# A change to a kernel

A Trainium2 kernel in raw Bass. Each change is traced through the code before it is run; then its result is given, and at the end why.

## The inputs

From the reference program:

~~~python
kernel_name = 'mk_adaln_attn_ffn_d2_seqx_r4_0f3c48'
~~~

The reference program's inputs, by name, type and shape:

~~~text
x: float32 [4, 512, 512]
fside_BxSxS_0: float32 [4, 512, 512]
cond_512: float32 [4, 128]
L0_cond_w: float32 [512]
L0_cond_u: float32 [512]
L0_attn_Wq: float32 [512, 512]
L0_attn_Wk: float32 [512, 512]
L0_attn_Wv: float32 [512, 512]
L0_attn_Wo: float32 [512, 512]
L0_attn_bo: float32 [512]
L0_cond2_w: float32 [512]
L0_cond2_u: float32 [512]
L0_ffn_rg_w: float32 [16, 512]
L0_ffn_ru_w: float32 [16, 512]
L0_ffn_extra_scale: float32 [16]
L0_ffn_extra_bias: float32 [16]
L0_ffn_Wg: float32 [16, 352, 512]
L0_ffn_Wu: float32 [16, 352, 512]
L0_ffn_Wd: float32 [16, 512, 352]
L0_ffn_Sg: float32 [704, 512]
L0_ffn_Su: float32 [704, 512]
L0_ffn_Sd: float32 [512, 704]
L1_cond_w: float32 [512]
L1_cond_u: float32 [512]
L1_attn_conv_w: float32 [512, 1, 4]
L1_attn_conv_b: float32 [512]
L1_attn_xproj_w: float32 [160, 512]
L1_attn_dtproj_w: float32 [512, 128]
L1_attn_dtproj_b: float32 [512]
L1_attn_A_log: float32 [512, 16]
L1_attn_D_skip: float32 [512]
L1_cond2_w: float32 [512]
L1_cond2_u: float32 [512]
L1_ffn_conv_w: float32 [512, 2]
L1_ffn_Wq: float32 [512, 256]
L1_ffn_Wk: float32 [512, 256]
L1_ffn_Wv: float32 [512, 512]
L1_ffn_Wg: float32 [512, 512]
L1_ffn_router_w: float32 [16, 32, 2]
L1_ffn_Wout: float32 [512, 512]
~~~

## The kernel

This version passes the check below. Parts that the changes do not touch are left out, as marked.

~~~python
from contextlib import ExitStack
import concourse.bass as bass
from concourse import mybir
F32 = mybir.dt.float32
I32 = mybir.dt.int32
U32 = mybir.dt.uint32
BF16 = mybir.dt.bfloat16
ALU = mybir.AluOpType
ACT = mybir.ActivationFunctionType
AX = mybir.AxisListType
ZERO = 1
P = 128
NB = 4
T = 512
C = 512
NC = C // P
NT = T // P
NK = NB * NC
NLAYER = 4
HEADS = 16
# ... lines 21 to 25 left out
EPS = 1e-5
E = 16
TOPK = 4
I = 352
# ... lines 30 to 33 left out
WBUF = 3
# ... lines 35 to 41 left out
        self.eng, self.sem, self.base, self.n = eng, sem, 0, 0
# ... lines 43 to 46 left out
    def sync(self):
        self.eng.wait_ge(self.sem, ZERO + self.base + self.n)
# ... lines 49 to 55 left out
def build(nc, io):
    ctx = ExitStack()
    with ctx:
        fresh = []
        def sem(name, stack=None):
            fresh.append((stack or ctx).enter_context(nc.semaphore(name)))
            return fresh[-1]
# ... lines 63 to 67 left out
                def _(sp):
                    for s in fresh:
                        sp.sem_inc(s, ZERO)
            fresh.clear()
        def sb(name, shape, dt=F32, stack=None):
            return (stack or ctx).enter_context(nc.sbuf_tensor(name, shape, dt))
# ... lines 74 to 78 left out
                def _(sp):
                    for s in held:
                        sp.sem_clear(s)
            stack.close()
        X = sb("X", [P, NK * T])
# ... lines 84 to 92 left out
        G_dram = nc.dram_tensor("G_scratch", [NLAYER * NK, P, T], F32, kind="Internal").ap()
# ... lines 94 to 125 left out
        def wkv_vector(dve, m, s, lk, own, euv_here=False, direct=False):
# ... lines 127 to 217 left out
                def _(pool):
                    pool.memset(ones[:], 1.0).then_inc(c_pool, 1)
                    pool.memset(ident[:], 0.0).then_inc(c_pool, 1)
                    pool.wait_ge(c_pool, ZERO + 2)
                    pool.affine_select(out=ident[:], in_=ident[:], compare_op=ALU.not_equal, fill=1.0, base=0,
                                       pattern=[[-1, P]], channel_multiplier=1).then_inc(c_pool, 1)
                    with pool.Fori(0, FIRST // 2) as i:
                        for s in range(2):
                            wkv_gpsimd(pool, i, s)
                @block.tensor
                def _(pe):
                    pe.wait_ge(c_pool, ZERO + 1)
                    pe.wait_ge(c_in, ZERO + 48)
                    pe.matmul(psum[0][:, 0:NB], ones[:], condT[:], start=True, stop=True).then_inc(c_pe, 1)
                @block.scalar
                def _(act):
                    act.wait_ge(c_pe, ZERO + 1)
                    act.activation(tf[:], psum[0][:, 0:NB], ACT.Sigmoid).then_inc(c_act, 1)
                    act.activation(ew[:], wst[:], ACT.Exp).then_inc(c_act, 1)
                    act.wait_ge(c_act, ZERO + 2)
                    act.activation(dcy[:], ew[:], ACT.Exp, scale=-1.0).then_inc(c_act, 1)
                    with act.Fori(0, FIRST // 2) as i:
                        for s in range(2):
                            wkv_scalar(act, i, s)
# ... lines 242 to 277 left out
        attention(nc, io, {**locals(), "sem": stage_sem, "pair": lambda n: [stage_sem(n + "0"), stage_sem(n + "1")]})
# ... lines 279 to 282 left out
def attention(nc, io, g):
    sb, sem, pair, X, ident, psum, G_dram = (g[k] for k in ("sb", "sem", "pair", "X", "ident", "psum", "G_dram"))
    wk_own, banks = g["wk_own"], g["banks"]
    ps_s, ps_t, ps_p, ps_c = psum[0:4], psum[4:6], psum[6], psum[7]
# ... lines 287 to 290 left out
    BUNCH = [[(0, 1, 2, 3)], [(0, 1), (2, 3)], [(0,), (1,), (2,), (3,)], [(0,), (1,), (2,), (3,)]]
# ... lines 292 to 303 left out
    def projected(x):
        b, s = x // ROW, x % ROW
        kind, row, part = [("q", b, 1), ("k", b, 1), ("o", b - 1, 0), ("o", b - 1, 1), ("o", b - 1, 2), ("o", b - 1, 3),
# ... lines 307 to 320 left out
    with ExitStack() as st:
        g["wkv_buffers"](st, "a")
        zeros = sb("zeros", [P, C], stack=st)
        wq, wk, wv, wo = (sb(f"at_w{n}", [P, NC, C], stack=st) for n in "qkvo")
# ... lines 325 to 337 left out
        rb = sb("rb", [P, T], stack=st)
# ... lines 339 to 363 left out
        with nc.Block() as block:
# ... lines 365 to 399 left out
            def _(pool):
                pool.memset(mask[:], 0.0).then_inc(a_mask, 1)
                pool.memset(zeros[:], 0.0).then_inc(a_mask, 1)
                pool.wait_ge(a_mask, ZERO + 2)
                pool.affine_select(out=mask[:], in_=mask[:], compare_op=ALU.is_ge, fill=MASKED, base=0,
                                   pattern=[[-1, P]], channel_multiplier=1).then_inc(a_mask, 1)
                for j in range(TILES):
                    g["wkv_gpsimd"](pool, *tile_at(j)[:2])
            @block.tensor
            def _(pe):
                def product(kind, b, part, out):
                    rc = r[b % 2]
# ... lines 412 to 417 left out
                def project(x):
                    kind, b, part = projected(x)
                    n = use_no[kind, b, part]
                    if n:
                        pe.wait_ge(a_pf, ZERO + n)
                    else:
                        pe.wait_ge(a_hf, ZERO + 1)
                    if kind == "o":
                        if b == 0 and part == 0:
                            pe.wait_ge(a_w[3], ZERO + 16)
                        pe.wait_ge(a_cn, ZERO + b * NHG + NHG)
                    else:
                        pe.wait_ge(a_r, ZERO + b + 1)
                    product(kind, b, part, ps_p[:]).then_inc(a_pr, 1)
# ... lines 432 to 472 left out
                def context(x):
                    grp, qt = x // NT, x % NT
                    b, hg = grp // NHG, grp % NHG
                    last = len(BUNCH[qt]) - 1
# ... lines 477 to 520 left out
            def _(act):
# ... lines 522 to 524 left out
                def evict(x):
                    kind, b, part = projected(x)
                    if kind == "o":
                        return
                    act.wait_ge(a_pr, ZERO + use_no[kind, b, part] + 1)
                    grp = b * NHG + part
                    if kind == "q":
                        act.activation(qT[grp % 2][:], ps_p[:], ACT.Copy, scale=float(DH) ** -0.5).then_inc(a_pf, 1)
                    elif kind == "k":
                        act.activation(kT[grp % 2][:], ps_p[:], ACT.Copy).then_inc(a_pf, 1)
                    else:
                        act.wait_ge(a_pv, ZERO + (b - 1) * ROW)
                        act.activation(v[b % 2][:, part, :], ps_p[:], ACT.Copy).then_inc(a_pf, 1)
# ... lines 538 to 549 left out
                def sigmoid(b):
                    if b >= 2:
                        act.wait_ge(a_pr, ZERO + use_no["k", b - 2, NHG - 1] + 1)
                    act.activation(r[b % 2][:].rearrange("p c t -> p (c t)"), X[:, b * NC * T:(b + 1) * NC * T],
                                   ACT.Sigmoid).then_inc(a_sig, 1)
# ... lines 555 to 565 left out
                def turned(x):
                    for i, heads in enumerate(BUNCH[x % NT]):
                        q, w = turn_no[x, i], slot_no[x, i]
                        if w >= RING:
                            act.wait_ge(a_pv, ZERO + slot_step[w - RING] + 1)
                        act.wait_ge(a_t, ZERO + q + 1)
                        n = len(heads) * (x % NT + 1) * P
                        act.activation(probT[w % RING][:, 0:n], ps_t[q % 2][:, 0:n], ACT.Copy).then_inc(a_te, 1)
# ... lines 574 to 599 left out
            def _(dve):
                own = Steps(dve, wk_own)
                own.n = FIRST * g["WKV_OWN"]
                def gated(b):
                    dve.wait_ge(a_g, ZERO + b * 16 + 16)
                    dve.wait_ge(a_sig, ZERO + b + 1)
                    rc = r[b % 2][:].rearrange("p c t -> p (c t)")
# ... lines 607 to 642 left out
                def add(b, m, bank):
                    xk = X[:, (b * NC + m) * T:(b * NC + m + 1) * T]
                    return dve.scalar_tensor_tensor(xk, bank, bo[:, m:m + 1], xk, ALU.add, ALU.add)
# ... lines 646 to 681 left out
def experts(nc, io, g):
    sb, sem, pair, X, ident, psum, G_dram = (g[k] for k in ("sb", "sem", "pair", "X", "ident", "psum", "G_dram"))
# ... lines 684 to 686 left out
    with ExitStack() as keep:
# ... lines 688 to 713 left out
        with ExitStack() as st:
# ... lines 715 to 726 left out
            before = sb("before", [P, P], stack=st)
# ... lines 728 to 743 left out
            with nc.Block() as block:
                @block.sync
                def _(sp):
# ... lines 747 to 758 left out
                    sp.dma_start(ebias[:], io["ebias"].to_broadcast([P, E])).then_inc(m_in, 16)
                    sp.dma_start(escale[:], io["escale"].to_broadcast([P, E])).then_inc(m_in, 16)
# ... lines 761 to 850 left out
                def _(act):
                    for b in range(NB):
                        if b >= 2:
                            act.wait_ge(m_r, ZERO + b - 1)
                        act.activation(sig[b % 2][:], X[:, b * NC * T:(b + 1) * NC * T], ACT.Sigmoid).then_inc(m_sig, 1)
                    def shared(b, copies):
                        for j, (_, n) in enumerate(SJ):
                            p, m = j % 2, b * (NSJ // 2) + j // 2
                            act.wait_ge(s_gu[p], ZERO + m + 1)
                            act.activation(ssl[p][0:n, :], ps_g[p][0:n, :], ACT.Silu).then_inc(s_sl[p], 1)
                            if copies:
                                act.activation(suu[p][0:n, :], ps_u[p][0:n, :], ACT.Copy).then_inc(s_sl[p], 1)
                    shared(0, True)
                    for t in range(TT):
                        p = t % 2
                        act.wait_ge(m_t[p], ZERO + t // 2 + 1)
                        act.activation(rtok[:, t, :], ps_t[p][:], ACT.Copy).then_inc(m_te[p], 1)
# ... lines 868 to 876 left out
                def _(dve):
# ... lines 878 to 903 left out
                    dve.tensor_tensor(S["s"], S["t0"], over_e(rt1["m"]), ALU.subtract).then_inc(m_d, 1)
# ... lines 905 to 970 left out
        GW, DW = NC * I, len(IJ) * C
        with ExitStack() as st:
            g["wkv_buffers"](st, "b")
            wg = sb("wg", [P, WBUF * GW], stack=st)
# ... lines 975 to 986 left out
            with nc.Block() as block:
                @block.sync
                def _(sp):
                    def load(n, m, q):
                        sp.wait_ge(b_tx[q % 2], ZERO + m)
                        sp.dma_start(xg[q][:], Xe[bass.ds(n * P, P)]).then_inc(b_x[q], 16)
# ... lines 993 to 1020 left out
                    for p in range(2):
                        sp.wait_ge(b_st[p], ZERO + 16 * NBLK // 2)
                        sp.wait_ge(g["wk_store"][p], ZERO + 16 * 2 * NK)
                @block.gpsimd
                def _(pool):
                    def load(e, s, first=False):
# ... lines 1027 to 1048 left out
                def _(pe):
# ... lines 1050 to 1056 left out
                    def gate(n, m, p, par):
# ... lines 1058 to 1107 left out
                def _(act):
# ... lines 1109 to 1112 left out
                    def evict_y(n, m, p):
                        act.wait_ge(b_y, ZERO + n + 1)
                        act.wait_ge(b_st[p], ZERO + m * 16)
                        act.activation(ys[p][:], ps_y[:], ACT.Copy).then_inc(b_ye, 1)
                    def body(i, tiles, first=False, last=False):
                        for q in range(UN):
                            n, m, p = i * UN + q, i * 2 + q // 2, q % 2
                            act.wait_ge(b_gate[p], ZERO + m + 1)
                            act.activation(sl[p][:], ps_g[p][:, 0:I], ACT.Silu).then_inc(b_sl[p], 1)
# ... lines 1122 to 1171 left out
def state_space(nc, io, g):
    sb, sem, pair, X, ident, psum, G_dram = (g[k] for k in ("sb", "sem", "pair", "X", "ident", "psum", "G_dram"))
    C_dram = nc.dram_tensor("C_scratch", [NS, T], F32, kind="Internal").ap()
    RING = 4
    TAPS = 4
# ... lines 1177 to 1198 left out
    SCALED = 2
    quarter = [slice(q * 32, q * 32 + 32) for q in range(P // 32)]
    v_in, v_c, v_sig, v_r, v_wf, v_cst, v_du, v_dl, v_a, v_dg = (
        sem(n) for n in ("v_in", "v_c", "v_sig", "v_r", "v_wf", "v_cst", "v_du", "v_dl", "v_a", "v_dg"))
# ... lines 1203 to 1212 left out
    with ExitStack() as st:
# ... lines 1214 to 1229 left out
        taps = sb("v_taps", [P, NC, TAPS], stack=st)
# ... lines 1231 to 1241 left out
        with nc.Block() as block:
            @block.sync
            def _(sp):
                sp.dma_start(taps[:], io["taps"]).then_inc(v_in, 16)
                sp.dma_start(cvec[:], io["cvec"]).then_inc(v_in, 16)
                sp.dma_start(xw[:], io["xprojT"].rearrange("(c p) n -> p c n", p=P)).then_inc(v_in, 16)
                sp.dma_start(dw[:], io["dtprojT"]).then_inc(v_in, 16)
                sp.dma_start(alog[:], io["alog"]).then_inc(v_in, 16)
# ... lines 1250 to 1267 left out
            def _(pool):
# ... lines 1269 to 1281 left out
                halves = [slice(0, NC // 2), slice(NC // 2, NC)]
                def delta_of(b):
                    pool.wait_ge(v_wf, ZERO + use_no["dl", b, NC - 1] + 1)
                    pool.wait_ge(v_ln, ZERO + b + 1)
                    for part in halves:
                        ins = pool.tensor_tensor(delta[b % 2][:, part, :], relu[:, part, :], delta[b % 2][:, part, :], ALU.add)
                    ins.then_inc(v_dl, 1)
                def product(b):
                    pool.wait_ge(v_dl, ZERO + b + 1)
                    for part in halves:
                        ins = pool.tensor_tensor(du[:, part, :], delta[b % 2][:, part, :], u[b][:, part, :], ALU.mult)
                    ins.then_inc(v_du, 1)
# ... lines 1294 to 1298 left out
                for m in range(ALL):
# ... lines 1300 to 1303 left out
                    for half in range(2):
                        two = slice(half * 2, half * 2 + 2)
                        pool.wait_ge(v_h, ZERO + m * NC + half * 2 + 2)
# ... lines 1307 to 1316 left out
            def _(pe):
# ... lines 1318 to 1332 left out
                def convolve(b, c):
                    pe.wait_ge(v_r, ZERO + b + 1)
                    for j in range(TAPS):
                        for r in range(NC):
                            mm = pe.matmul(ps_w[quarter[r], :], diag[quarter[c], r, j, :],
                                           R[quarter[c], b * NC + r, j:j + T], start=j == 0, stop=j == TAPS - 1)
                    return mm
                def project_dt(b):
                    pe.wait_ge(v_wf, ZERO + use_no["cv", b, NC - 1] + 1)
# ... lines 1342 to 1439 left out
            def _(act):
                def sigmoid(b):
                    act.wait_ge(d_x, ZERO + (b + 1) * NT)
                    if b:
                        act.wait_ge(v_r, ZERO + b)
                    act.activation(sig[:].rearrange("p c t -> p (c t)"), X[:, b * NC * T:(b + 1) * NC * T], ACT.Sigmoid
                                   ).then_inc(v_sig, 1)
# ... lines 1447 to 1450 left out
                def softplus(b, c):
# ... lines 1452 to 1455 left out
                    act.activation(d, ps_w[:], ACT.Abs, bias=cvec[:, 1, c:c + 1]).then_inc(v_soft, 1)
                    act.activation(relu[:, c, :], ps_w[:], ACT.Relu, bias=cvec[:, 1, c:c + 1]).then_inc(v_wf, 1)
                    act.wait_ge(v_soft, ZERO + i * 2 + 1)
                    act.activation(d, d, ACT.Exp, scale=-1.0).then_inc(v_soft, 1)
                def logarithm(b):
                    act.wait_ge(v_soft, ZERO + (b + 1) * NC * 2)
                    act.activation(delta[b % 2][:], delta[b % 2][:], ACT.Ln, bias=1.0).then_inc(v_ln, 1)
# ... lines 1463 to 1488 left out
                def row(b):
                    act.wait_ge(v_wf, ZERO + use_no["du", b, NT - 1] + 1)
                    for n in range(NS):
# ... lines 1492 to 1494 left out
                        for tt in range(SCALED):
                            act.activation(scaled[m % 2][:, tt, :], duT[b % 2][:, tt, :], ACT.Copy,
                                           scale=bT[b % 2][:, tt, n:n + 1])
                        for tt in range(SCALED, NT):
                            ins = act.activation(bd[m % 2][:, tt - SCALED, :], ident[:], ACT.Copy,
                                                 scale=bT[b % 2][:, tt, n:n + 1])
                        ins.then_inc(v_bd, 1)
# ... lines 1502 to 1512 left out
                        if m == 2:
                            sigmoid(NB - 1)
                            act.wait_ge(v_sig, ZERO + NB)
                            act.activation(sig[:], sig[:], ACT.Copy, scale=g["tfs"][:, NB - 1:NB]).then_inc(v_sig, 1)
# ... lines 1517 to 1519 left out
                act.activation(A[:], aexp[:], ACT.Copy, scale=-1.0).then_inc(v_a, 1)
                act.wait_ge(v_a, ZERO + 2)
                sigmoid(0)
                for t in range(TT):
                    for use in FRONT.get(t, []):
                        take(*use)
                    if t == 7:
                        sigmoid(1)
                    elif t == 11:
                        sigmoid(2)
                for b in range(NB):
                    row(b)
            @block.vector
            def _(dve):
                def row_of(b, c):
                    return X[:, (b * NC + c) * T:(b * NC + c + 1) * T]
                def add(t):
                    p, b = t % NT, t // NT
                    at = X[:].rearrange("p (k t) -> p k t", k=NK)[:, b * NC:b * NC + NC, p * P:p * P + P]
                    dve.wait_ge(d_done[p], ZERO + b + 1)
                    dve.tensor_tensor(at, at, ps_y[p][:].rearrange("p (c t) -> p c t", c=NC), ALU.add).then_inc(d_x, 1)
# ... lines 1541 to 1591 left out
                for c in range(NC):
                    for j in range(TAPS):
                        dve.tensor_scalar(diag[:, c, j, :], eye[:], taps[:, c, j:j + 1], None, ALU.mult
# ... lines 1595 to 1597 left out
                for t in range(TT):
# ... lines 1599 to 1605 left out
                    elif t == 9:
                        gated(1)
                    elif t == 12:
                        delta_of(0)
                        product(0)
                    elif t == 13:
                        gated(2)
                for b in range(NB):
                    row(b)
                take(NB - 1)
def linear_attention(nc, io, g):
    sb, sem, pair, X, ident, psum, G_dram = (g[k] for k in ("sb", "sem", "pair", "X", "ident", "psum", "G_dram"))
# ... lines 1618 to 1627 stand in the diff
    with ExitStack() as st:
# ... lines 1629 to 1641 stand in the diff
        oT = sb("f_oT", [P, NC, L * P], stack=st)
# ... lines 1643 to 1671 stand in the diff
                    if t + 2 < JT:
                        load(t + 2)
                    sp.wait_ge(f_out, ZERO + t * NC + NC)
# ... lines 1675 to 1698 stand in the diff
                            mm = pe.transpose(ps_t[l % 2][:, c * P:c * P + P], o[:, l, c * P:c * P + P], ident[:])
                        mm.then_inc(f_t[l % 2], 1)
                    for p in range(2):
                        pe.wait_ge(f_te[p], ZERO + t * 2 + 2)
                    for m in range(NC):
                        if t or m >= 2:
                            pe.wait_ge(f_out, ZERO + t * NC + m - 1)
                        for c in range(NC):
# ... lines 1707 to 1718 stand in the diff
                    if t:
                        act.wait_ge(f_cv, ZERO + t * 2 * NC)
                    act.activation(r[:], X[:].rearrange("p (k t) -> p k t", k=NK)[:, :, t * P:t * P + P], ACT.Sigmoid
# ... lines 1722 to 1763 stand in the diff
                    for l in range(L):
# ... lines 1765 to 1779 stand in the diff
                    own.sync()
                def convolve(t):
                    dve.wait_ge(f_g, ZERO + t * 16 + 16)
                    dve.wait_ge(f_sig, ZERO + t + 1)
# ... lines 1784 to 1792 stand in the diff
                    dve.wait_ge(f_cv, ZERO + t * 2 * NC + NC)
                    for c in range(NC):
                        dve.scalar_tensor_tensor(cv[:, NC + c::NC, :], r[:, c:NK - NC:NC, :], taps[:, c, 0:1],
                                                 cv[:, NC + c::NC, :], ALU.mult, ALU.add).then_inc(f_cv, 1)
                def add(t, m):
                    dve.wait_ge(f_w[m % 2], ZERO + t * 2 + m // 2 + 1)
                    if m == 0 and t:
                        dve.wait_ge(f_st, ZERO + t * 16)
# ... lines 1801 to 1881 stand in the diff
    hk = C // 2 // HEADS
    inv = (1.0 / 10000.0 ** (np.arange(0, hk, 2, dtype=np.float32) / hk)).astype(np.float32)
    a = np.arange(NB, dtype=np.float32)[:, None] * inv[None, :]
    return np.stack([np.cos(a), np.sin(a)]).astype(np.float32).reshape(1, -1)
def prepare(inputs):
    import numpy as np
    n = {k: np.asarray(v) for k, v in inputs.items()}
    def tiles(a):
        return np.ascontiguousarray(a.reshape(NB, T, NC, P).transpose(0, 2, 3, 1).reshape(NK, P, T))
    def columns(a):
        return np.ascontiguousarray(a.reshape(-1, P).T)
    inner = np.arange(C).reshape(NC, NC, 32).transpose(1, 0, 2).reshape(C)
    names = ["L0_cond", "L0_cond2", "L1_cond", "L1_cond2"]
    return {
# ... lines 1896 to 1907 left out
        "taps": np.ascontiguousarray(n["L1_attn_conv_w"].reshape(NC, P, 4).transpose(1, 0, 2)),
        "cvec": columns(np.stack([n["L1_attn_conv_b"], n["L1_attn_dtproj_b"], n["L1_attn_D_skip"]])[:, inner]).reshape(P, 3, NC),
        "alog": np.ascontiguousarray(n["L1_attn_A_log"][inner].reshape(NC, P, NS).transpose(1, 0, 2)),
        "Wqk": np.ascontiguousarray(np.concatenate([n["L1_ffn_Wq"], n["L1_ffn_Wk"]], 1)),
        "fWv": n["L1_ffn_Wv"], "fWg": n["L1_ffn_Wg"], "fWout": n["L1_ffn_Wout"],
        "ftaps": np.ascontiguousarray(n["L1_ffn_conv_w"].reshape(NC, P, 2).transpose(1, 0, 2)),
        "fr": np.ascontiguousarray(n["L1_ffn_router_w"].reshape(C, 2).T).reshape(1, 2 * C),
        "cs": rotary(),
# ... lines 1916 to 1919 left out
def kernel(**inputs):
# ... lines 1921 to 1925 left out
    io = {k: nc.dram_tensor("in_" + k, a.shape, mybir.dt.from_np(a.dtype), kind="ExternalInput").ap()
          for k, a in arrays.items()}
    io["out"] = nc.dram_tensor("out", (NK, P, T), F32, kind="ExternalOutput").ap()
    build(nc, io)
    got = run(nc, [{"in_" + k: a for k, a in arrays.items()}], core_ids=[0]).results[0]["out"]
    return np.ascontiguousarray(got.reshape(NB, NC, P, T).transpose(0, 3, 1, 2).reshape(NB, T, C))
~~~

## The check

Each version is built for the chip and then run in the instruction-level simulator with its race detector on. The run must end, and the outputs must be finite and agree with the reference within bounds. A version can fail by a data race, a semaphore race, a deadlock, NaN or inf, wrong values, a read of memory that it has not written, or a refusal by the build. The simulator fills memory that was never written with NaN and refuses most reads of bytes that still belong to an earlier tile.

## Change 1, to the kernel above

~~~diff
--- before.py
+++ after.py
@@ -1618,10 +1618,13 @@
     L = NB
     DK = C // 2
     HK, HV = DK // HEADS, C // HEADS
+    JT = T // P
+    USES = ["d"] + ["v"] * L + ["k"] * L + ["g"] * L
+    ROUTER, VALUES, KEYS, GATES, END = 0, 1, 1 + L, 1 + 2 * L, 1 + 3 * L
     f_in, f_g, f_sig, f_r, f_cv, f_xs, f_own, f_o, f_std, f_sc, f_d, f_st, f_var, f_out = (
         sem(n) for n in ("f_in", "f_g", "f_sig", "f_r", "f_cv", "f_xs", "f_own", "f_o", "f_std", "f_sc", "f_d",
                          "f_st", "f_var", "f_out"))
-    f_p, f_pf = ([sem(f"{n}{j}") for j in range(4)] for n in ("f_p", "f_pf"))
+    f_p, f_pf, f_w2 = (sem(n) for n in ("f_p", "f_pf", "f_w2"))
     f_wt = [sem(f"f_wt{j}") for j in range(4)]
     f_t, f_te, f_w = (pair(n) for n in ("f_t", "f_te", "f_w"))
     g["start"]()
@@ -1629,13 +1632,10 @@
         wqk, wv, wg, wo = (sb(f"f_w{n}", [P, NC, C], stack=st) for n in ("qk", "v", "g", "o"))
         gt = sb("f_gt", [P, NK, P], stack=st)
         r = sb("f_rt", [P, NK, P], stack=st)
-        cv = sb("f_conv", [P, NK, P], stack=st)
-        xs = sb("f_xst", [P, NK, P], stack=st)
-        qk = [sb(f"f_qk{j}", [P, L, 2 * DK], stack=st) for j in range(2)]
-        v = [sb(f"f_v{j}", [P, L, C], stack=st) for j in range(2)]
+        xs = [sb(f"f_xst{j}", [P, NK, P], stack=st) for j in range(2)]
+        qk = [sb(f"f_qk{j}", [P, L, 2 * DK], stack=st) for j in range(3)]
+        v = [sb(f"f_v{j}", [P, L, C], stack=st) for j in range(3)]
         gate = [sb(f"f_gate{j}", [P, L, C], stack=st) for j in range(2)]
-        ra = sb("f_ra", [P, L, 2 * HEADS, HK // 2], stack=st)
-        rb = sb("f_rb", [P, L, 2 * HEADS, HK // 2], stack=st)
         rot = sb("f_rot", [P, L, 2 * HEADS, HK], stack=st)
         vw = sb("f_vw", [P, L, C], stack=st)
         o = sb("f_ot", [P, L, C], stack=st)
@@ -1643,29 +1643,33 @@
         xo = sb("f_xo", [P, NK, P], stack=st)
         cs = sb("f_cs", [P, 2, L, HK // 2], stack=st)
         taps = sb("f_taps", [P, NC, 2], stack=st)
-        rr = sb("f_rr", [P, 2, C], stack=st)
-        rd = sb("f_rd", [P, C], stack=st)
+        w2 = sb("f_w2t", [P, NC, HEADS], stack=st)
         eps = sb("f_eps", [P, 1], stack=st)
+        dd = [sb(f"f_dd{j}", [P, L * HEADS], stack=st) for j in range(3)]
         tiny = {n: sb(f"f_{n}", [P, L * HEADS], stack=st) for n in
-                ("dd", "ad", "sel", "sc_", "cnt", "rc", "fl", "mu", "var_", "std_", "rs")}
-        same = sb("f_same", [P, L, L, HEADS], stack=st)
+                ("ad", "sel", "sc_", "cnt", "rc", "fl", "mu", "var_", "std_", "rs")}
+        earlier = sb("f_earlier", [P, L, L, HEADS], stack=st)
         dots = sb("f_dots", [P, L, L, HEADS], stack=st)
         ps_p, ps_t, ps_w = psum[0:4], psum[4:6], psum[6:8]
-        JT = T // P
+        rr = o[:, 0:2, :]
+        rd = oT[:, 0, :]
+        halves = vw[:].rearrange("p l c -> p (l c)")
+        ra, rb = (halves[:, j * L * DK:(j + 1) * L * DK].rearrange("p (l h d) -> p l h d", l=L, d=HK // 2) for j in range(2))
+        same = vw[:, L - 1, DK:].rearrange("p (l m h) -> p l m h", l=L, m=L)
         with nc.Block() as block:
             @block.sync
             def _(sp):
-                sp.dma_start(taps[:], io["ftaps"]).then_inc(f_in, 16)
-                sp.dma_start(cs[:].rearrange("p a l d -> p (a l d)"), io["cs"].to_broadcast([P, 2 * L * HK // 2])
-                             ).then_inc(f_in, 16)
-                sp.dma_start(rr[:].rearrange("p a c -> p (a c)"), io["fr"].to_broadcast([P, 2 * C])).then_inc(f_in, 16)
                 def load(t):
                     if t:
                         sp.wait_ge(f_r, ZERO + t * L)
                     sp.dma_start(gt[:], G_dram[3 * NK:4 * NK].rearrange("k p t -> p k t")[:, :, t * P:t * P + P]
                                  ).then_inc(f_g, 16)
                 load(0)
-                for i, (w, n) in enumerate(((wqk, "Wqk"), (wv, "fWv"), (wg, "fWg"), (wo, "fWout"))):
+                sp.dma_start(taps[:], io["ftaps"]).then_inc(f_in, 16)
+                sp.dma_start(cs[:].rearrange("p a l d -> p (a l d)"), io["cs"].to_broadcast([P, 2 * L * HK // 2])
+                             ).then_inc(f_in, 16)
+                sp.dma_start(rr.rearrange("p a c -> p (a c)"), io["fr"].to_broadcast([P, 2 * C])).then_inc(f_in, 16)
+                for i, (w, n) in enumerate(((wv, "fWv"), (wqk, "Wqk"), (wg, "fWg"), (wo, "fWout"))):
                     sp.dma_start(w[:], io[n].rearrange("(c p) n -> p c n", p=P)).then_inc(f_wt[i], 16)
                 load(1)
                 for t in range(JT):
@@ -1675,24 +1679,44 @@
                     sp.dma_start(io["out"].rearrange("k p t -> p k t")[:, :, t * P:t * P + P], xo[:]
                                  ).then_inc(f_st, 16)
                 sp.wait_ge(f_st, ZERO + 16 * JT)
+            @block.gpsimd
+            def _(pool):
+                pool.memset(dots[:], 0.0).then_inc(f_w2, 1)
+                pool.memset(earlier[:], 1.0).then_inc(f_w2, 1)
+                for l in range(L - 1):
+                    if l == 0:
+                        pool.wait_ge(f_w2, ZERO + 2)
+                    pool.memset(earlier[:, l, l + 1:, :], 0.0).then_inc(f_w2, 1)
             @block.tensor
             def _(pe):
-                def project(t):
-                    pe.wait_ge(f_xs, ZERO + t + 1)
+                def project(t, first, stop):
+                    if first == 0:
+                        pe.wait_ge(f_xs, ZERO + t + 1)
+                    x = xs[t % 2]
+                    for use in range(first, stop):
+                        i = t * END + use
+                        if t == 0 and use in (ROUTER, VALUES, KEYS, GATES):
+                            if use == ROUTER:
+                                pe.wait_ge(f_w2, ZERO + L + 2)
+                            else:
+                                pe.wait_ge(f_wt[use // L], ZERO + 16)
+                        if i >= 4:
+                            pe.wait_ge(f_pf, ZERO + i - 3)
+                        ps = ps_p[i % 4]
+                        if USES[use] == "d":
+                            for l in range(L):
+                                for c in range(NC):
+                                    mm = pe.matmul(ps[:, l * HEADS:(l + 1) * HEADS], x[:, l * NC + c, :], w2[:, c, :],
+                                                   start=c == 0, stop=c == NC - 1)
+                        else:
+                            w, l = {"v": wv, "k": wqk, "g": wg}[USES[use]], (use - 1) % L
+                            for c in range(NC):
+                                mm = pe.matmul(ps[:], x[:, l * NC + c, :], w[:, c, :], start=c == 0, stop=c == NC - 1)
+                        mm.then_inc(f_p, 1)
+                def output(t):
                     for l in range(L):
-                        for j, w in enumerate((wqk, wv, wg)):
-                            use = l * 3 + j
-                            if not (t or l):
-                                pe.wait_ge(f_wt[j], ZERO + 16)
-                            if t or use >= 4:
-                                pe.wait_ge(f_pf[use % 4], ZERO + t * 3 + use // 4)
-                            for c in range(NC):
-                                mm = pe.matmul(ps_p[use % 4][:], xs[:, l * NC + c, :], w[:, c, :],
-                                               start=c == 0, stop=c == NC - 1)
-                            mm.then_inc(f_p[use % 4], 1)
-                def output(t):
-                    pe.wait_ge(f_o, ZERO + t + 1)
-                    for l in range(L):
+                        if l % 2 == 0:
+                            pe.wait_ge(f_o, ZERO + t * 2 + l // 2 + 1)
                         if t or l >= 2:
                             pe.wait_ge(f_te[l % 2], ZERO + t * 2 + l // 2)
                         for c in range(NC):
@@ -1707,12 +1731,15 @@
                             mm = pe.matmul(ps_w[m % 2][:], wo[:, c, m * P:m * P + P], oT[:, c, :],
                                            start=c == 0, stop=c == NC - 1)
                         mm.then_inc(f_w[m % 2], 1)
-                project(0)
+                project(0, ROUTER, END)
+                project(1, ROUTER, END)
                 pe.wait_ge(f_wt[3], ZERO + 16)
-                for t in range(JT):
-                    if t + 1 < JT:
-                        project(t + 1)
-                    output(t)
+                for t in range(2, JT):
+                    project(t, ROUTER, GATES)
+                    output(t - 2)
+                    project(t, GATES, END)
+                output(JT - 2)
+                output(JT - 1)
             @block.scalar
             def _(act):
                 def sigmoid(t):
@@ -1722,42 +1749,38 @@
                                    ).then_inc(f_sig, 1)
                 def silu(t):
                     act.wait_ge(f_cv, ZERO + (t + 1) * 2 * NC)
-                    act.activation(xs[:], cv[:], ACT.Silu).then_inc(f_xs, 1)
-                def evict(t, use):
-                    l, j = use // 3, use % 3
-                    act.wait_ge(f_p[use % 4], ZERO + t * 3 + use // 4 + 1)
-                    if use == 0 and t >= 2:
-                        act.wait_ge(f_o, ZERO + t - 1)
-                    ps = ps_p[use % 4]
-                    if j == 0:
-                        act.activation(qk[t % 2][:, l, 0:DK], ps[:, 0:DK], ACT.Silu)
-                        ins = act.activation(qk[t % 2][:, l, DK:], ps[:, DK:], ACT.Copy)
-                    elif j == 1:
-                        ins = act.activation(v[t % 2][:, l, :], ps[:], ACT.Copy)
-                    else:
-                        ins = act.activation(gate[t % 2][:, l, :], ps[:], ACT.Silu)
-                    ins.then_inc(f_pf[use % 4], 1)
-                sigmoid(0)
-                silu(0)
-                sigmoid(1)
-                for use in range(3 * L):
-                    evict(0, use)
-                silu(1)
-                for t in range(JT):
-                    for use in range(3 * L):
-                        if t + 1 < JT:
-                            evict(t + 1, use)
-                        if use == 3 and t + 2 < JT:
-                            sigmoid(t + 2)
-                        if use == 5:
-                            act.wait_ge(f_d, ZERO + t * 2 + 1)
-                            act.activation(tiny["sc_"][:], tiny["ad"][:], ACT.Sigmoid).then_inc(f_sc, 1)
-                        if use == 8:
-                            act.wait_ge(f_d, ZERO + t * 2 + 2)
-                            act.activation(vw[:], o[:], ACT.Square).then_inc(f_sc, 1)
-                            act.wait_ge(f_var, ZERO + t + 1)
-                            act.activation(tiny["std_"][:], tiny["var_"][:], ACT.Sqrt, bias=eps[:], scale=1.0 / HV
-                                           ).then_inc(f_std, 1)
+                    act.activation(xs[t % 2][:], xs[t % 2][:], ACT.Silu).then_inc(f_xs, 1)
+                def evict(t, first, stop):
+                    for use in range(first, stop):
+                        i = t * END + use
+                        act.wait_ge(f_p, ZERO + i + 1)
+                        if use == ROUTER and t >= 3:
+                            act.wait_ge(f_o, ZERO + (t - 2) * 2)
+                        if use == GATES and t >= 2:
+                            act.wait_ge(f_o, ZERO + (t - 1) * 2)
+                        ps, l = ps_p[i % 4], (use - 1) % L
+                        if USES[use] == "d":
+                            ins = act.activation(dd[t % 3][:], ps[:, 0:L * HEADS], ACT.Copy)
+                        elif USES[use] == "k":
+                            act.activation(qk[t % 3][:, l, 0:DK], ps[:, 0:DK], ACT.Silu)
+                            ins = act.activation(qk[t % 3][:, l, DK:], ps[:, DK:], ACT.Copy)
+                        elif USES[use] == "v":
+                            ins = act.activation(v[t % 3][:, l, :], ps[:], ACT.Copy)
+                        else:
+                            ins = act.activation(gate[t % 2][:, l, :], ps[:], ACT.Silu)
+                        ins.then_inc(f_pf, 1)
+                def score(t):
+                    act.wait_ge(f_d, ZERO + t * 3 + 1)
+                    act.activation(tiny["sc_"][:], tiny["ad"][:], ACT.Sigmoid).then_inc(f_sc, 1)
+                def squares(t):
+                    for half in range(2):
+                        act.wait_ge(f_d, ZERO + t * 3 + half + 2)
+                        two = slice(half * 2, half * 2 + 2)
+                        act.activation(vw[:, two, :], o[:, two, :], ACT.Square).then_inc(f_sc, 1)
+                    act.wait_ge(f_var, ZERO + t + 1)
+                    act.activation(tiny["std_"][:], tiny["var_"][:], ACT.Sqrt, bias=eps[:], scale=1.0 / HV
+                                   ).then_inc(f_std, 1)
+                def turned(t):
                     if t:
                         for p in range(2):
                             act.wait_ge(f_w[p], ZERO + t * 2)
@@ -1765,15 +1788,40 @@
                         act.wait_ge(f_t[l % 2], ZERO + t * 2 + l // 2 + 1)
                         act.activation(oT[:, :, l * P:l * P + P], ps_t[l % 2][:].rearrange("p (c t) -> p c t", c=NC),
                                        ACT.Copy).then_inc(f_te[l % 2], 1)
-                    if t + 2 < JT:
-                        silu(t + 2)
+                sigmoid(0)
+                silu(0)
+                sigmoid(1)
+                evict(0, ROUTER, VALUES)
+                silu(1)
+                evict(0, VALUES, GATES)
+                score(0)
+                evict(0, GATES, END)
+                sigmoid(2)
+                evict(1, ROUTER, KEYS)
+                silu(2)
+                evict(1, KEYS, KEYS + 2)
+                squares(0)
+                evict(1, KEYS + 2, END)
+                score(1)
+                evict(2, ROUTER, KEYS)
+                sigmoid(3)
+                evict(2, KEYS, GATES)
+                turned(0)
+                silu(3)
+                squares(1)
+                evict(2, GATES, END)
+                score(2)
+                evict(3, ROUTER, GATES)
+                turned(1)
+                squares(2)
+                evict(3, GATES, END)
+                score(3)
+                turned(2)
+                squares(3)
+                turned(3)
             @block.vector
             def _(dve):
                 own = Steps(dve, f_own)
-                dve.wait_ge(f_in, ZERO + 48)
-                own(dve.memset(eps[:], EPS))
-                own(dve.tensor_tensor(rd[:], rr[:, 1, :], rr[:, 0, :], ALU.subtract))
-                own.sync()
                 K = {k: x[:] for k, x in tiny.items()}
                 def do(ins):
                     own(ins)
@@ -1784,9 +1832,10 @@
                     for l in range(L):
                         x, y = r[:, l * NC:(l + 1) * NC, :], gt[:, l * NC:(l + 1) * NC, :]
                         dve.scalar_tensor_tensor(x, x, g["tfs"][:, l:l + 1], y, ALU.mult, ALU.mult).then_inc(f_r, 1)
-                    if t:
-                        dve.wait_ge(f_xs, ZERO + t)
+                    if t >= 2:
+                        dve.wait_ge(f_p, ZERO + (t - 1) * END)
                     dve.wait_ge(f_r, ZERO + t * L + L)
+                    cv = xs[t % 2]
                     for c in range(NC):
                         dve.tensor_scalar(cv[:, c::NC, :], r[:, c::NC, :], taps[:, c, 1:2], None, ALU.mult
                                           ).then_inc(f_cv, 1)
@@ -1801,81 +1850,119 @@
                     dve.tensor_tensor(xo[:, m::NC, :],
                                       X[:].rearrange("p (k t) -> p k t", k=NK)[:, m::NC, t * P:t * P + P],
                                       ps_w[m % 2][:].rearrange("p (l t) -> p l t", l=L), ALU.add).then_inc(f_out, 1)
+                def router():
+                    dve.wait_ge(f_in, ZERO + 48)
+                    own(dve.memset(eps[:], EPS))
+                    do(dve.tensor_tensor(rd, rr[:, 1, :], rr[:, 0, :], ALU.subtract))
+                    dve.wait_ge(f_wt[0], ZERO + 16)
+                    do(dve.tensor_tensor(vw[:], wv[:], rd.rearrange("p (o c) -> p o c", o=1).to_broadcast([P, NC, C]),
+                                         ALU.mult))
+                    dve.wait_ge(f_w2, ZERO + L + 1)
+                    dve.tensor_reduce(w2[:].rearrange("p c h -> p (c h)"),
+                                      vw[:].rearrange("p c (h d) -> p (c h) d", d=HV), AX.X, ALU.add).then_inc(f_w2, 1)
                 def attend(t):
-                    V, QK = v[t % 2], qk[t % 2]
-                    for j in range(4):
-                        dve.wait_ge(f_pf[j], ZERO + t * 3 + 3)
-                    do(dve.tensor_tensor(vw[:], V[:], rd[:].rearrange("p (o c) -> p o c", o=1).to_broadcast([P, L, C]),
-                                         ALU.mult))
-                    do(dve.tensor_reduce(K["dd"], vw[:].rearrange("p l (h d) -> p (l h) d", d=HV), AX.X, ALU.add))
-                    own(dve.tensor_scalar(K["sel"], K["dd"], 0.0, None, ALU.is_gt))
-                    dve.scalar_tensor_tensor(K["ad"], K["dd"], -1.0, K["dd"], ALU.mult, ALU.max).then_inc(f_d, 1)
-                    if t:
-                        add(t - 1, 1)
+                    V, QK = v[t % 3], qk[t % 3]
+                    last = t == JT - 1
+                    dve.wait_ge(f_pf, ZERO + t * END + VALUES)
+                    own(dve.tensor_scalar(K["sel"], dd[t % 3][:], 0.0, None, ALU.is_gt))
+                    dve.scalar_tensor_tensor(K["ad"], dd[t % 3][:], -1.0, dd[t % 3][:], ALU.mult, ALU.max).then_inc(f_d, 1)
+                    own.sync()
+                    dve.wait_ge(f_pf, ZERO + t * END + GATES)
                     q4 = QK[:].rearrange("p l (h d) -> p l h d", d=HK)
                     x1, x2 = q4[:, :, :, 0:HK // 2], q4[:, :, :, HK // 2:]
                     cos, sin = (cs[:, a].rearrange("p l (o d) -> p l o d", o=1).to_broadcast([P, L, 2 * HEADS, HK // 2])
                                 for a in range(2))
-                    own(dve.tensor_tensor(ra[:], x1, cos, ALU.mult))
-                    do(dve.tensor_tensor(rb[:], x2, sin, ALU.mult))
-                    do(dve.tensor_tensor(rot[:, :, :, 0:HK // 2], ra[:], rb[:], ALU.subtract))
-                    if t:
-                        add(t - 1, 2)
-                    own(dve.tensor_tensor(ra[:], x2, cos, ALU.mult))
-                    do(dve.tensor_tensor(rb[:], x1, sin, ALU.mult))
-                    do(dve.tensor_tensor(rot[:, :, :, HK // 2:], ra[:], rb[:], ALU.add))
-                    if t:
-                        add(t - 1, 3)
+                    own(dve.tensor_tensor(ra, x1, cos, ALU.mult))
+                    do(dve.tensor_tensor(rb, x2, sin, ALU.mult))
+                    do(dve.tensor_tensor(rot[:, :, :, 0:HK // 2], ra, rb, ALU.subtract))
+                    own(dve.tensor_tensor(ra, x2, cos, ALU.mult))
+                    do(dve.tensor_tensor(rb, x1, sin, ALU.mult))
+                    do(dve.tensor_tensor(rot[:, :, :, HK // 2:], ra, rb, ALU.add))
                     sel = K["sel"].rearrange("p (l h) -> p l h", l=L)
+                    do(dve.tensor_tensor(same, K["sel"].rearrange("p (o l h) -> p o l h", o=1, l=L)
+                                         .to_broadcast([P, L, L, HEADS]),
+                                         K["sel"].rearrange("p (l o h) -> p l o h", l=L, o=1)
+                                         .to_broadcast([P, L, L, HEADS]), ALU.is_equal))
+                    do(dve.tensor_tensor(same, same, earlier[:], ALU.mult))
+                    do(dve.tensor_reduce(K["cnt"], same.rearrange("p l m h -> p l h m"), AX.X, ALU.add))
+                    own(dve.reciprocal(K["rc"], K["cnt"]))
+                    if t >= 2:
+                        add(t - 2, 2)
+                        add(t - 2, 3)
                     for l in range(L):
                         n = l + 1
                         ql = rot[:, l:l + 1, 0:HEADS, :].rearrange("p o h d -> p o (h d)").to_broadcast([P, n, DK])
                         km = rot[:, 0:n, HEADS:, :].rearrange("p m h d -> p m (h d)")
-                        own(dve.tensor_tensor(same[:, l, 0:n, :], sel[:, 0:n, :],
-                                              sel[:, l:l + 1, :].to_broadcast([P, n, HEADS]), ALU.is_equal))
                         do(dve.tensor_tensor(vw[:, 0:n, 0:DK], km, ql, ALU.mult))
-                        own(dve.tensor_reduce(K["cnt"].rearrange("p (l h) -> p l h", l=L)[:, l, :],
-                                              same[:, l, 0:n, :].rearrange("p m h -> p h m"), AX.X, ALU.add))
                         do(dve.tensor_reduce(dots[:, l, 0:n, :], vw[:, 0:n, 0:DK].rearrange("p m (h d) -> p m h d", d=HK),
                                              AX.X, ALU.add))
-                        own(dve.tensor_tensor(dots[:, l, 0:n, :], dots[:, l, 0:n, :], same[:, l, 0:n, :], ALU.mult))
-                    do(dve.reciprocal(K["rc"], K["cnt"]))
-                    dve.wait_ge(f_sc, ZERO + t * 2 + 1)
+                    do(dve.tensor_tensor(dots[:], dots[:], same, ALU.mult))
+                    dve.wait_ge(f_sc, ZERO + t * 3 + 1)
                     do(dve.scalar_tensor_tensor(K["fl"], K["sc_"], float(HK) ** -0.5, K["rc"], ALU.mult, ALU.mult))
-                    fl = K["fl"].rearrange("p (l h) -> p l h", l=L)
+                    do(dve.tensor_tensor(dots[:], dots[:], K["fl"].rearrange("p (l o h) -> p l o h", l=L, o=1)
+                                         .to_broadcast([P, L, L, HEADS]), ALU.mult))
+                    if t + 2 < JT:
+                        convolve(t + 2)
                     if t:
                         for p in range(2):
                             dve.wait_ge(f_t[p], ZERO + t * 2)
-                    for l in range(L):
-                        n = l + 1
-                        do(dve.tensor_tensor(dots[:, l, 0:n, :], dots[:, l, 0:n, :],
-                                             fl[:, l:l + 1, :].to_broadcast([P, n, HEADS]), ALU.mult))
-                        do(dve.tensor_tensor(vw[:, 0:n, :].rearrange("p m (h d) -> p m h d", d=HV),
-                                             V[:, 0:n, :].rearrange("p m (h d) -> p m h d", d=HV),
-                                             dots[:, l, 0:n, :].rearrange("p m (h o) -> p m h o", o=1)
-                                             .to_broadcast([P, n, HEADS, HV]), ALU.mult))
-                        do(dve.tensor_reduce(o[:, l, :], vw[:, 0:n, :].rearrange("p m c -> p c m"), AX.X, ALU.add))
-                    o3 = o[:].rearrange("p l (h d) -> p (l h) d", d=HV)
-                    def wide(a):
-                        return a.rearrange("p (n o) -> p n o", o=1).to_broadcast([P, L * HEADS, HV])
-                    do(dve.tensor_reduce(K["mu"], o3, AX.X, ALU.add))
+                    def weighed(out, l, m):
+                        n = m.stop - m.start
+                        return dve.tensor_tensor(out.rearrange("p m (h d) -> p m h d", d=HV),
+                                                 V[:, m, :].rearrange("p m (h d) -> p m h d", d=HV),
+                                                 dots[:, l, m, :].rearrange("p m (h o) -> p m h o", o=1)
+                                                 .to_broadcast([P, n, HEADS, HV]), ALU.mult)
+                    own(weighed(o[:, 0:1, :], 0, slice(0, 1)))
+                    do(weighed(vw[:, 0:2, :], 1, slice(0, 2)))
+                    do(dve.tensor_tensor(o[:, 1, :], vw[:, 0, :], vw[:, 1, :], ALU.add))
+                    do(weighed(vw[:, 0:3, :], 2, slice(0, 3)))
+                    do(dve.tensor_tensor(vw[:, 0, :], vw[:, 0, :], vw[:, 1, :], ALU.add))
+                    do(dve.tensor_tensor(o[:, 2, :], vw[:, 0, :], vw[:, 2, :], ALU.add))
+                    do(weighed(vw[:], 3, slice(0, 4)))
+                    do(dve.tensor_tensor(vw[:, 0:2, :], vw[:, 0:2, :], vw[:, 2:4, :], ALU.add))
+                    do(dve.tensor_tensor(o[:, 3, :], vw[:, 0, :], vw[:, 1, :], ALU.add))
+                    if last:
+                        add(t - 1, 0)
+                    def wide(a, half):
+                        n = L * HEADS // 2
+                        return a[:, half * n:(half + 1) * n].rearrange("p (n o) -> p n o", o=1).to_broadcast([P, n, HV])
+                    def part(a, half):
+                        return a[:, half * 2:half * 2 + 2, :].rearrange("p l (h d) -> p (l h) d", d=HV)
+                    some = [slice(half * L * HEADS // 2, (half + 1) * L * HEADS // 2) for half in range(2)]
+                    for half in range(2):
+                        own(dve.tensor_reduce(K["mu"][:, some[half]], part(o, half), AX.X, ALU.add))
+                    own.sync()
                     do(dve.tensor_scalar(K["mu"], K["mu"], 1.0 / HV, None, ALU.mult))
-                    dve.tensor_tensor(o3, o3, wide(K["mu"]), ALU.subtract).then_inc(f_d, 1)
-                    dve.wait_ge(f_sc, ZERO + t * 2 + 2)
-                    dve.tensor_reduce(K["var_"], vw[:].rearrange("p l (h d) -> p (l h) d", d=HV), AX.X, ALU.add
-                                      ).then_inc(f_var, 1)
+                    for half in range(2):
+                        dve.tensor_tensor(part(o, half), part(o, half), wide(K["mu"], half), ALU.subtract).then_inc(f_d, 1)
+                    if last:
+                        add(t - 1, 1)
+                    for half in range(2):
+                        dve.wait_ge(f_sc, ZERO + t * 3 + half + 2)
+                        ins = dve.tensor_reduce(K["var_"][:, some[half]], part(vw, half), AX.X, ALU.add)
+                        if half:
+                            ins.then_inc(f_var, 1)
+                        else:
+                            own(ins)
+                    if last:
+                        add(t - 1, 2)
+                    dve.wait_ge(f_pf, ZERO + (t + 1) * END)
+                    do(dve.tensor_tensor(o[:], o[:], gate[t % 2][:], ALU.mult))
+                    if last:
+                        add(t - 1, 3)
                     dve.wait_ge(f_std, ZERO + t + 1)
                     do(dve.reciprocal(K["rs"], K["std_"]))
-                    do(dve.tensor_tensor(o3, o3, wide(K["rs"]), ALU.mult))
-                    dve.tensor_tensor(o[:], o[:], gate[t % 2][:], ALU.mult).then_inc(f_o, 1)
+                    for half in range(2):
+                        dve.tensor_tensor(part(o, half), part(o, half), wide(K["rs"], half), ALU.mult).then_inc(f_o, 1)
+                    if t and not last:
+                        add(t - 1, 0)
+                        add(t - 1, 1)
                 convolve(0)
+                router()
                 convolve(1)
                 for t in range(JT):
                     attend(t)
-                    if t + 2 < JT:
-                        convolve(t + 2)
-                    add(t, 0)
-                for m in range(1, NC):
+                for m in range(NC):
                     add(JT - 1, m)
 def rotary():
     import numpy as np
~~~

### Trace

1. Hunks in order.
 - Names: `JT`, `USES` (1+4+4+4 = 13 entries), `END` = 13, `KEYS` = 5, `GATES` = 9. `f_p` and `f_pf` become single semaphores; `f_w2` is new.
 - Buffers: `cv`, `ra`, `rb`, `rr`, `rd` and `same` lose their own storage. `xs` is doubled, `qk` and `v` go from two buffers to three, `dd` leaves `tiny` and becomes three buffers, and `w2`, `earlier` are new. `rr` lies in `o`, `rd` in `oT`, and `ra`, `rb`, `same` in `vw`.
 - sync: `load(0)` moves ahead of the DMAs of taps, cs and rr; `wv` loads first.
 - gpsimd: new memsets of `dots` and `earlier`, counted on `f_w2`.
 - tensor: `project` takes a range of uses, and a router product goes through `w2`. `output` waits twice on `f_o` per tile.
 - scalar: new `evict`, `score`, `squares`, `turned` and a hand-written order.
 - vector: the opening block with `dve.wait_ge(f_in, ZERO + 48)` and `own.sync()` is removed. A similar wait stands in `router()`. `convolve` writes `xs[t % 2]`, and `attend` is rewritten.
 - Calls: `convolve(0)`, `router()`, `convolve(1)`, then the attends.

2. `f_w2`. Memset of `dots` gives 1, `earlier` 2, then `for l in range(L - 1)` gives 3, 4, 5 after `pool.wait_ge(f_w2, ZERO + 2)`. Vector waits `ZERO + L + 1` = 5 and its reduce makes 6; tensor waits `L + 2` = 6. Every wait needs all earlier increments, so only one set of increments can meet it.

3. Weights. `f_wt[use // L]` gives 1//4 = 0 for `wv`, 5//4 = 1 for `wqk`, 9//4 = 2 for `wg`. The load order `(wv, wqk, wg, wo)` matches. `router()` waits on `f_wt[0]` before reading `wv`.

4. Projection banks. Use i lies in `ps_p[i % 4]`. For i = 4 the wait is `f_pf` >= 1, the eviction of use 0; for i = 51 (t=3, use 12) it is 48, the eviction of i = 47. The evictor waits `f_p` >= i+1, and evictions run in i order. In the router use, four groups lie in disjoint 16-column ranges of one bank, each running to its end before the next starts. By the Trainium skill's PSUM page, a later `first_mm` clears bits and leaves data, so finished sums stay.

5. `xs` reuse. `convolve(2)` writes `xs[0]` after `f_p` >= 13, which is the last product of `project(0)`. `convolve(3)` waits 26. Silu works in place after `f_cv` >= (t+1)*8. Each holds.

6. Aliases in `vw`. `halves` has 2048 elements; `ra` takes 0:1024 and `rb` 1024:2048. `same` is `vw[:, 3, 256:]`, 4*4*16 = 256 elements, written after the last read of `rb`. The dot products use `vw[:, 0:n, 0:DK]`, columns 0:256, which do not meet `same`. The final read of `same` comes before `weighed` writes `vw`, with a sync between. No overlap is left open.

7. Aliases `rr` and `rd`. The rr DMA writes `o[:, 0:2, :]`, and `router()` waits `f_in` >= 48 before reading it. `rd` in `oT` is written and read by vector with `do`. `turned(0)` writes `oT` only after transposes that depend on `f_o`, well past the router.

8. The reduce into `K["cnt"]` has a [P, 64] output and a [P, 4, 16, 4] input reduced on X. The element counts agree, 64 each. Whether the builder demands equal dims is not shown, so no fault can rest on it.

9. Could the hand order stall? `evict(2, GATES, END)` needs `f_o` >= 2, from `attend(0)`, whose squares are already issued. `output(0)` at m = 2 needs `f_out` >= 1 from `add(0, 0)` at the end of `attend(1)`. That end needs `turned(0)`'s transposes, `silu(3)` and `squares(1)`, all ahead of the gate evictions of tile 2, and it needs `f_pf` >= 26 only. `convolve(3)` inside `attend(1)` needs `sigmoid(3)`, issued among the tile 2 evictions before the gates. At the tail `attend(3)` adds tile 2 between its own steps, while `turned(2)` needs only `f_t` and `f_w`. No cycle appears.

10. The removed vector block. It held `dve.wait_ge(f_in, ZERO + 48)` before everything else. Which later reads leaned on it? `convolve` reads `taps[:, c, 1:2]` and `taps[:, c, 0:1]`; `attend` reads `cs`; `router` reads `rr`. The latter two come after `router()`'s wait, but the call order is `convolve(0)` first.

11. Is another wait in front of the taps read in `convolve(0)`? Its lines are `f_g` >= 16, `f_sig` >= 1, four products counted on `f_r`, then `f_r` >= 4, then `dve.tensor_scalar(cv[:, c::NC, :], r[:, c::NC, :], taps[:, c, 1:2], ...)`. For t = 0 the `f_p` wait is skipped. `f_g` is raised by `load(0)`, a different DMA, now issued before the taps DMA. `f_sig` comes from `sigmoid(0)`, which waits on nothing of `f_in`. `f_r` is vector's own. The taps DMA raises only `f_in`, which nobody has waited on by then.

12. Could the shared sync queue order them? The taps DMA is issued after the gate DMA, so even the full `f_g` count says nothing of it. The DMA page of the Trainium skill also says that completion is not FIFO per issuing engine and that only the full completion semaphore shows landed data. So the DMA write of `taps` and the vector reads in `convolve(0)` are unordered. The gate tile is 1 MiB and `taps` is 4 KiB, so the bytes may well have landed by the time of the read; values may look right while the ordering is absent.

13. Weighing. The only fault followed to its end is the `taps` read in `convolve(0)`, unordered on every schedule with the DMA that fills it. A race detector should report it as a data race. A NaN or unwritten read would appear only if the small DMA landed late, which is less likely. The remaining hand-offs count out correctly. The forecast is a data race on `taps`.

Verdict before the run: it fails with a data race (chance of passing: 6 in 100).

### Result

The version failed with a data race.

~~~text
RaceCondition: Single-core race (core 0)
READ(f_taps) without proper synchronization with prior op WRITE(f_taps) that updates f_in to 17, but this READ only waited on f_in >= 0. The prior op is SDMA packets on HWDGE queue of SP (qSPDynamicHW) engines 0,1,2,3,4,5,6,7,8,9,10,11,12,13,14,15 (#409 on engine 0).
Prior Instruction I-15795 :  SP DMACopy out=[dt.float32@f_taps_set:[[8, 128], [1, 8]]] in=[dt.float32@in_ftaps_set:[[8, 128], [1, 8]]] queue=qSPDynamicHW mode=Copy oob_is_err=True cce_op=AluOpType.bypass single_packet=False ant_dge_precooked=True  update:S[f_in]+=16
Current Instruction I-16531 : DVE TensorScalarPtr wait:S[f_r]>=5 out=[dt.float32@f_xst0_set:[[2048, 128], [512, 4], [1, 128]]] in=[dt.float32@f_rt_set:[[2048, 128], [512, 4], [1, 128]], dt.float32@f_taps_set+1:[[8, 128], [1, 1]]] op0=AluOpType.mult reverse0=False op1=AluOpType.bypass reverse1=False apply_transpose=False is_tensor_scalar_addr=False is_scalar_tensor_tensor=False is_tensor_tensor_scan=False negate_second_output=False  update:S[f_cv]++1
~~~

## Trying a fix

Steps 10 to 12 found it: the prior write is the `taps` DMA taking `f_in` to 17, the current read belongs to `convolve(0)`. All three DMAs sharing `f_in` need 48. Step 9 missed a hidden deadlock, also mended: `convolve(3)` needs `load(3)`, which stands behind `f_out`.

~~~diff
--- before.py
+++ after.py
@@ -1672,8 +1672,7 @@
                 for i, (w, n) in enumerate(((wv, "fWv"), (wqk, "Wqk"), (wg, "fWg"), (wo, "fWout"))):
                     sp.dma_start(w[:], io[n].rearrange("(c p) n -> p c n", p=P)).then_inc(f_wt[i], 16)
-                load(1)
+                for t in range(1, JT):
+                    load(t)
                 for t in range(JT):
-                    if t + 2 < JT:
-                        load(t + 2)
                     sp.wait_ge(f_out, ZERO + t * NC + NC)
                     sp.dma_start(io["out"].rearrange("k p t -> p k t")[:, :, t * P:t * P + P], xo[:]
@@ -1958,4 +1957,5 @@
                         add(t - 1, 0)
                         add(t - 1, 1)
+                dve.wait_ge(f_in, ZERO + 48)
                 convolve(0)
                 router()
~~~

The full `f_in` count orders `taps` before `convolve(0)`; its DMAs wait on nothing from vector. Left alone, `convolve(3)` in `attend(1)` would want `f_g` at 64, while `load(3)` waited behind `f_out` at 4, reached only in `attend(2)`. Issued first, `load(3)` needs only `f_r` at 12, from `convolve(2)` in `attend(0)`, and the first store needs nothing earlier. A further hidden fault remains the main risk. Chance of passing: 85 in 100.

The patched version passed the check.

The run confirms that the two hunks together pass; it tested neither alone, so the deadlock in the unpatched order rests on the code. The patched version was not run on a chip. The patch cures the race. Its price is an overlap: the gate products of tile 0 now also wait for `taps`, `cs` and `rr`. A wait directly before the tap products in `convolve` would spare that. The wait in `router()` is now redundant.

## Why change 1 failed

The rule is that a read of DMA-written bytes must be ordered after that DMA's completion, as by a wait on its own full count; the DMA page of the Trainium skill states that once the full increment has arrived, the data has landed. In the passing kernel that wait stood at the top of the vector program, ahead of every `convolve`.

The second rule is that a wait must not depend on work that its own engine issues later. Before the change, all four adds of tile 0 came ahead of `convolve(3)`, so sync could pass its first output wait and issue `load(3)`.

A chip is exposed to the race too: the read could take stale taps. Whether it does on silicon is not run.

The trace in hindsight. The real cause was reached, and steps 10 to 12 decided it. Step 9 is false where it says that no cycle appears, and so is step 13 where it says that the remaining hand-offs count out correctly. In the failing version sync issues `load(3)` only after `sp.wait_ge(f_out, ZERO + t * NC + NC)` for t = 0, which needs all four adds of tile 0. Vector waits for `load(3)` inside `attend(1)`, while `add(0, 0)` and `add(0, 1)` stand at the end of `attend(1)` and the other two in `attend(2)`. Read from the code, that is a deadlock behind the race; the run reported the race. The doubt of step 8 about the reduce into `K["cnt"]` is settled for the builder, since the patched version keeps that line and passes. Its pass does not bear out step 9 for the failing version, because the patch issues `load(2)` and `load(3)` before the output loop and so breaks that cycle.

To carry over. When a change moves an opening wait into a helper, list each buffer that wait covered and check that every reader called before the helper still comes after a wait for that DMA's full count, made on its own engine or carried to it through another semaphore.
